# Sign-weight grouped attention, low-rank cross-attention and low-rank gated feed-forward

A Trainium2 kernel in raw Bass, and a series of changes to it. Each change is traced through the code, then its result is given.

Each engine runs its own program over the shared list `ORDER` and takes the steps that belong to it; semaphores, awaited through `Port.wait_ge`, order the engines against each other. In self-attention the tensor engine transposes signs of the weights, which the vector engine copies into `sW`, and multiplies them with the transposed tokens `hT`, and the scalar engine scales each query or key result row by `chan` into the high half of one of two `hl` buffers. Query and key weight rows are loaded by `"(i d) n -> d i n"`, with scales permuted to match through `sc_mixed`, so one SP DMA spreads the 128 rows of `hl` over four heads. Three such DMAs per step fill three 32-partition homes of `kst` or `qst` with high and low parts, and `stacked[s % 2]` counts them. The score matmuls wait on that count, and later phases do cross-attention and the feed-forward in the same style.

## The inputs

The reference program's inputs, by name, type and shape:

~~~text
x: float32 [8, 256, 1024]
ctx_4096: float32 [8, 256, 1024]
L0_attn_q_weight: float32 [1024, 1024]
L0_attn_q_scale: float32 [1024]
L0_attn_k_weight: float32 [256, 1024]
L0_attn_k_scale: float32 [256]
L0_attn_v_weight: float32 [256, 1024]
L0_attn_v_scale: float32 [256]
L0_attn_o_weight: float32 [1024, 1024]
L0_attn_o_scale: float32 [1024]
L0_xattn_Wq_d: float32 [1024, 128]
L0_xattn_W_qk: float32 [128, 1024]
L0_xattn_Wkv_d: float32 [1024, 64]
L0_xattn_Wv_u: float32 [64, 1024]
L0_ffn_U1: float32 [1024, 256]
L0_ffn_V1: float32 [256, 5504]
L0_ffn_U2: float32 [2752, 256]
L0_ffn_V2: float32 [256, 1024]
L0_ffn_b1: float32 [5504]
L0_ffn_b2: float32 [1024]
~~~

## The kernel

This version passes the check below. Parts that the changes do not touch are left out, as marked.

~~~python
from contextlib import ExitStack
import concourse.bass as bass
from concourse import mybir
F32 = mybir.dt.float32
F32R = mybir.dt.float32r
F16 = mybir.dt.float16
ALU = mybir.AluOpType
ACT = mybir.ActivationFunctionType
AX = mybir.AxisListType
BATCH, SEQ, D = 8, 256, 1024
P = 128
TOK = BATCH * SEQ
KB = D // P
GT = 512
NG = TOK // GT
TILES = GT // P
GB = GT // SEQ
QT = SEQ // P
HEADS, KV_HEADS = 32, 8
HD = D // HEADS
REP = HEADS // KV_HEADS
KVD = KV_HEADS * HD
KT = KVD // P
UH = GB * REP
XH, XD = 16, 64
XPAIRS = XH // 2
LQ = 128
XUH = GB * 2
INTER, RANK = 2752, 256
RB = RANK // P
FB = (INTER + P - 1) // P
FLAST = INTER - (FB - 1) * P
CB = 4
CHUNKS = (FB + CB - 1) // CB
LN_EPS = 1e-5
SIGN_EPS = 1e-8
PASSES = ((0, 0), (0, 1), (1, 0))
AHEAD = 3
SELF_UNITS = NG * KV_HEADS
SELF_HEADS = SELF_UNITS * UH
SELF_SETS = SELF_HEADS // REP
ON_SCALAR_SELF, ON_SCALAR_CROSS = (1, 4, 6), (1, 3, 5, 7)
QB, VB, OB = KB, KB + KT, KB + 2 * KT
NSC = OB + KB
# ... lines 45 to 116 left out
        def put(u, i, *piece, side=side):
            side.setdefault(u * UH + i, []).append(piece)
# ... lines 119 to 279 left out
ORDER = self_order() + [("phase", 2)] + cross_order() + [("phase", 3)] + ffn_order()
BANKED = {"scales": "scales_out", "sturn": "sevac", "turn": "split", "row_v": "row_v_out", "row_o": "row_o_out",
# ... lines 282 to 284 left out
CHUNKED = ("q", "down")
def bank_uses():
    free, count, out = [(0, None), (1, None)], [0, 0], {}
    back = {v: k for k, v in BANKED.items()}
    for step in ORDER:
        if step[0] in BANKED and not (step[0] in CHUNKED and step[-1]):
            b, giver = free.pop(0)
            key = step[1:-1] if step[0] in CHUNKED else step[1:]
            out[(BANKED[step[0]], *key)] = (b, count[b], giver)
            count[b] += 1
        elif step[0] in back:
            free.append((out[step][0], step))
    return out
def ordinals(*kinds):
    return {step: i for i, step in enumerate(s for s in ORDER if s[0] in kinds)}
# ... lines 300 to 320 left out
BANK_USE = bank_uses()
ROWS, ROWS_BEFORE = row_buffers()
SPLIT = ordinals("split")
NORM = ordinals("norm")
SIGN = ordinals("sign")
EVAC_SIGN = ordinals("sevac")
STACK = ordinals("k_out", "q_out")
XSTACK = ordinals("xq_out")
STORES = {}
# ... lines 330 to 334 left out
def set_of(n):
    return n // REP if n < SELF_HEADS else SELF_SETS + (n - SELF_HEADS) // 2
def unit_of(n):
    return n // UH if n < SELF_HEADS else SELF_UNITS + (n - SELF_HEADS) // XUH
class Port:
    def __init__(self, eng):
        self.eng, self.met = eng, {}
    def wait_ge(self, sem, value):
        if self.met.get(id(sem), 0) < value:
            self.eng.wait_ge(sem, value)
            self.met[id(sem)] = value
def as_f32(a):
    return a.bitcast(F32) if a.dtype == F32R else a
def build_program(nc, x, ctx_in, wq, qs, wk, ks, wv, vs, wo, os_, wq_d, w_qk, wkv_d, wv_u,
                  u1, v1, u2, v2, b1, b2, out):
    ctx = ExitStack()
    def sb(name, shape, dt, where=ctx):
        return where.enter_context(nc.sbuf_tensor(name, shape, dt))
    def semaphore(name):
        return ctx.enter_context(nc.semaphore(name))
    x1 = nc.dram_tensor("x1_scratch", [TOK, D], F32, kind="Internal").ap()
    x2 = nc.dram_tensor("x2_scratch", [TOK, D], F32, kind="Internal").ap()
    rows = lambda a, tile: a[tile * P:(tile + 1) * P, :]
    cols = lambda a, g, j: a[g * GT:(g + 1) * GT, j * P:(j + 1) * P].rearrange("(a p) n -> p a n", p=P)
    ident = sb("ident", [P, P], F32)
    neg_half = sb("neg_half", [P, 1], F32)
    row_tile = {"xin": [sb(f"xin{i}", [P, D], F32) for i in range(3)],
                "xres": [sb(f"x_res{i}", [P, D], F32) for i in range(2)]}
    bn = [sb(f"bn{i}", [P, 16], F32) for i in range(2)]
    attn_mem = ExitStack()
    ident16 = sb("ident16", [P, P], F16, attn_mem)
    ones = sb("ones", [P, P], F32, attn_mem)
    prob = [sb(f"prob{i}", [P, GT], F32, attn_mem) for i in range(3)]
    probT = [sb(f"probT{i}", [P, GT], F32, attn_mem) for i in range(6)]
    tmp = [sb(f"tmp{i}", [P, GT], F32, attn_mem) for i in range(2)]
    neg_max = [sb(f"neg_max{i}", [P, QT], F32, attn_mem) for i in range(4)]
    row_sums = [sb(f"row_sums{i}", [P, 4, REP], F32, attn_mem) for i in range(3)]
    mem = ExitStack()
    sW = sb("signs_qkv", [P, KB, D + 2 * KVD], F16, mem)
    sWo = sb("signs_o", [P, KB, D], F32R, mem)
    sc_rows = sb("scale_rows", [NSC, P], F32, mem)
    sc_mixed = tmp[0][0:NSC, 0:P]
    sc = sb("scale_cols", [P, NSC], F32, mem)
    abs_sum = sb("abs_sum", [P, NSC], F32, mem)
    s_mean = sb("s_mean", [P, NSC], F32, mem)
    chan = sb("channel_scale", [P, NSC], F32, mem)
    row_scale = {"v": sb("v_scale_all", [P, KVD], F32, mem), "o": sb("o_scale_all", [P, D], F32, mem)}
    sg = [sb(f"sign{i}", [P, D], F16, mem) for i in range(2)]
    hT = [sb("hT_hi", [P, KB, GT], F16, mem), sb("hT_lo", [P, KB, GT], F16, mem)]
    kst = sb("k_stack", [P, KV_HEADS, GT], F32R, mem)
    vall = sb("v_all", [P, TILES, KVD], F32, mem)
    hl = [sb(f"hi_lo{i}", [P, 2, GT], F32R, mem) for i in range(2)]
    qst = [sb(f"q_stack{i}", [P, REP, GT], F32R, mem) for i in range(2)]
    OT = [sb("attnT_hi", [P, KB, GT], F32R, mem), sb("attnT_lo", [P, KB, GT], F32R, mem)]
    r_all = sb("recip_all", [P, 4, REP, HD], F32, mem)
    R_sb = sb("recipT", [P, GT], F32, mem)
    OTn = sb("attnT", [P, GT], F32, mem)
# ... lines 392 to 418 left out
    u2s = [[sb(f"u2_{n}{i}", [P, RB, P], F32R, mem) for n in ("hi", "lo")] for i in range(3)]
    pT = [[sb(f"pT{i}_{n}", [P, RB, GT], F32R, mem) for n in ("hi", "lo")] for i in range(2)]
    inner = [sb(f"inner{i}", [P, GT], F32, mem) for i in range(2)]
    inner_hl = [sb(f"inner_hl{i}", [P, 2, GT], F32R, mem) for i in range(2)]
    zT = [sb(f"zT_{n}", [P, RB, GT], F32R, mem) for n in ("hi", "lo")]
    b1c = sb("b1_cols", [P, 2 * FB], F32, mem)
    b2_all = sb("b2_all", [P, D], F32, mem)
    mem.close()
    b1_rows = inner[1]
    bank = [ctx.enter_context(nc.psum_tensor(f"bank{i}", [P, GT], F32)) for i in range(8)]
    scores, turned, attn, proj = bank[0:3], bank[3:5], bank[5], bank[6:8]
    z_banks = bank[4:6]
    names = ("consts zeroed scale_landed scale_mixed scale_cols abs chan mean_dve sign sign_set diag row_set "
             "row_copied ln_stat ln_pow ln_done split_hi split_lo stack_hi stack_lo v_set "
             "scored maxed exped flipped valued recip recip_all recipT attn_out attn_hi attn_lo o_dve "
             "raw_qd raw_kvd raw_qk raw_vu raw_hi raw_lo cq_hi cq_lo ckv_hi ckv_lo xstack_hi xstack_lo "
             "xv_dve xv_act xrecip xcopied xnormed xadded "
             "u2_zero b1_zero b1_landed b1_set b2_landed u1_hi u1_lo p_hi p_lo v2_hi v2_lo "
             "iw_zero iw_hi iw_lo dw_hi dw_lo gate_up silu inner inner_hi inner_lo z_done z_hi z_lo y_dve").split()
    sem = {n: semaphore(n) for n in names}
    proj_full = [semaphore(f"proj{i}_full") for i in range(2)]
    evacuated = [semaphore(f"turned{i}_evacuated") for i in range(2)]
    landed = {"xin": [semaphore(f"xin{i}_landed") for i in range(3)],
              "xres": [semaphore(f"x_res{i}_landed") for i in range(2)]}
    stored = [semaphore(f"x_res{i}_stored") for i in range(2)]
    stacked = [semaphore(f"hi_lo{i}_stacked") for i in range(2)]
    xstacked = [semaphore(f"xhi_lo{i}_stacked") for i in range(2)]
    xg_landed = [semaphore(f"x_group{j}_landed") for j in range(XPAIRS)]
    x2_stored = [semaphore(f"x2_stored{j}") for j in range(XPAIRS)]
    iw_landed = [semaphore(f"inner_weights{c}_landed") for c in range(CHUNKS)]
    last_stored = [semaphore(f"last_out_stored{m}") for m in range(TILES)]
    def bank_of(*out_step):
        b, use, _ = BANK_USE[out_step]
        return proj[b], proj_full[b], use
    def copied_out(kind, *at):
        if kind == "scales_out":
            return sem["scale_cols"], 1
        if kind == "sevac":
            return sem["sign_set"], EVAC_SIGN[(kind, *at)] + 1
        if kind == "split":
            return sem["split_lo"], SPLIT[(kind, *at)] + 1
# ... lines 460 to 484 left out
    def bank_free(e, *out_step):
        giver = BANK_USE[out_step][2]
        if giver:
            e.wait_ge(*copied_out(*giver))
    def row_of(*load_step):
        ring, b, use = ROWS[load_step]
        return row_tile[ring][b], landed[ring][b], 16 * (use + 1)
    def released(load):
        if load[0] == "wload":
            return sem["sign"], SIGN["sign", load[1]] + 1
        if load[0] == "load":
            _, full, use = bank_of("split", *load[1:], 1)
            return full, use + 1
        if load[0] == "u1_load":
            return sem["u1_lo"], load[1] + 1
        if load[0] == "v2_load":
            return sem["v2_lo"], load[1] + 1
        return stored[ROWS[load][1]], 16 * STORES[load]
    def x1_ready(e, g):
        for m in range(TILES):
            e.wait_ge(*released(("o_load", g, m)))
    def turned_into(ph):
        return hT if ph == "x" else hT3 if ph == "z" else actT[ph]
    def group_turned(e, ph, g):
        e.wait_ge(sem["split_lo"], max(SPLIT["split", ph, g, m, 1] for m in range(TILES)) + 1)
    def turned_free(e, ph, g):
        if g:
            last_use = {"x": ("q_out", g - 1, KV_HEADS - 1), "y": ("lowq_out", g - 1), "c": ("lowkv_out", g - 1),
                        "z": ("down_out", g - 1, RB - 1)}[ph]
            _, full, use = bank_of(*last_use)
            e.wait_ge(full, use + 1)
    def sums_of(n):
        U = unit_of(n)
        i = n % UH if n < SELF_HEADS else (n - SELF_HEADS) % XUH
        b, r = divmod(i, REP if n < SELF_HEADS else 2)
        return [row_sums[U % 3][:, b * QT + a, r:r + 1] for a in range(QT)]
    def self_unit(U):
        return divmod(U, KV_HEADS)
    def cross_unit(U):
        return divmod(U - SELF_UNITS, XPAIRS)
    def first_head(U):
        return U * UH if U < SELF_UNITS else SELF_HEADS + (U - SELF_UNITS) * XUH
    def weight_rows(idx):
        if idx < VB:
            tile = rows(wq, idx) if idx < QB else rows(wk, idx - QB)
            return tile.rearrange("(i d) n -> d i n", d=HD)
        if idx < OB:
            return rows(wv, idx - VB)
        return rows(wo, idx - OB)
    def sign_home(idx):
        return sWo[:, :, (idx - OB) * P:(idx - OB + 1) * P] if idx >= OB else sW[:, :, idx * P:(idx + 1) * P]
    def inner_gu(f, n):
        return v1_all[:, :, :, f * P:f * P + n].rearrange("p r s n -> p s r n")
    ROW_FIRST = {"v": (VB, KT), "o": (OB, KB)}
    row_numbers = {("v", 0): 0, ("o", 0): 1, ("o", 1): 2}
    diag_first = {("v", 0): 0, ("o", 0): KT, ("o", 1): KT + 4}
    def tensor_program(e):
        pe = e.eng
        for kind, *at in ORDER:
            if kind == "scales":
                J, full, use = bank_of("scales_out")
                e.wait_ge(sem["consts"], 3)
                e.wait_ge(sem["scale_landed"], 64)
                pe.transpose(J[:, 0:NSC], sc_rows[:, :], ident[0:NSC, 0:NSC])
                e.wait_ge(sem["scale_mixed"], 1)
                pe.transpose(J[:, NSC:2 * NSC], sc_mixed[:, :], ident[0:NSC, 0:NSC]).then_inc(full, 1)
            elif kind == "sturn":
                J, full, use = bank_of("sevac", *at)
                J16 = J[:, :].bitcast(F16)
                src = sg[SIGN["sign", at[0]] % 2]
                e.wait_ge(sem["consts"], 3)
                e.wait_ge(sem["sign"], SIGN["sign", at[0]] + 1)
                bank_free(e, "sevac", *at)
                for kb in range(KB):
                    t = pe.transpose(J16[:, kb * P:(kb + 1) * P], src[:, kb * P:(kb + 1) * P], ident16[:, :])
                t.then_inc(full, 1)
            elif kind == "turn":
                ph, g, m, half = at
# ... lines 563 to 569 left out
                for i in range(4):
                    kb = 4 * half + i
                    t = pe.transpose(J[:, i * P:(i + 1) * P], src[:, kb * P:(kb + 1) * P], ident[:, :])
                t.then_inc(full, 1)
            elif kind in ("row_v", "row_o"):
                which = kind[-1]
                J, full, use = bank_of(kind + "_out", *at)
                n = min(4, ROW_FIRST[which][1])
                e.wait_ge(sem["consts"], 4)
                bank_free(e, kind + "_out", *at)
                for i in range(n):
                    d = diag_first[which, at[0]] + i
                    e.wait_ge(sem["diag"], d + 1)
                    t = pe.matmul(J[:, i * P:(i + 1) * P], ones[:, :], tmp[d % 2][:, 0:P], start=True, stop=True)
                    t.then_inc(full, 1) if i == n - 1 else t.then_inc(sem["row_set"], 1)
            elif kind == "k":
                g, kt = at
                J, full, use = bank_of("k_out", g, kt)
                group_turned(e, "x", g)
                e.wait_ge(sem["sign_set"], EVAC_SIGN["sevac", QB + kt] + 1)
                bank_free(e, "k_out", g, kt)
                for kb in range(KB):
# ... lines 592 to 595 left out
            elif kind == "v":
                g, pair = at
                J, full, use = bank_of("v_out", g, pair)
                group_turned(e, "x", g)
                e.wait_ge(sem["sign_set"], EVAC_SIGN["sevac", VB + 1] + 1)
                bank_free(e, "v_out", g, pair)
                for i in range(2):
                    m = 2 * pair + i
                    for kb in range(KB):
                        for p in range(2):
                            t = pe.matmul(J[:, i * KVD:(i + 1) * KVD], hT[p][:, kb, m * P:(m + 1) * P],
                                          sW[:, kb, D + KVD:D + 2 * KVD],
                                          start=kb == 0 and p == 0, stop=kb == KB - 1 and p == 1)
                t.then_inc(full, 1)
            elif kind == "q":
                g, tq, kb = at
                J, full, use = bank_of("q_out", g, tq)
                if kb == 0:
                    group_turned(e, "x", g)
                    e.wait_ge(sem["sign_set"], EVAC_SIGN["sevac", tq] + 1)
                    bank_free(e, "q_out", g, tq)
                for p in range(2):
                    t = pe.matmul(J[:, :], sW[:, kb, tq * P:(tq + 1) * P], hT[p][:, kb, :],
                                  start=kb == 0 and p == 0, stop=kb == KB - 1 and p == 1)
                if kb == KB - 1:
                    t.then_inc(full, 1)
            elif kind == "score" and at[0] < SELF_HEADS:
                n = at[0]
                U = unit_of(n)
                g, tq = self_unit(U)
                b, r = divmod(n % UH, REP)
                S = scores[n % 3]
                for step in (("q_out", g, tq), ("k_out", g, tq // (P // HD))):
                    s = STACK[step]
                    e.wait_ge(stacked[s % 2], 48 * (s // 2 + 1))
                e.wait_ge(sem["zeroed"], 3)
                if n > 2:
                    e.wait_ge(sem["exped"], n - 2)
                for a in range(QT):
                    t = pe.matmul(S[:, a * SEQ:(a + 1) * SEQ],
                                  qst[U % 2][:, r, b * SEQ + a * P:b * SEQ + (a + 1) * P],
                                  kst[:, tq, b * SEQ:(b + 1) * SEQ], start=True, stop=True)
                t.then_inc(sem["scored"], 1)
            elif kind == "score":
                n = at[0]
                U = unit_of(n)
                g, j = cross_unit(U)
                b, r = divmod((n - SELF_HEADS) % XUH, 2)
                S = scores[n % 3]
# ... lines 645 to 648 left out
                for a in range(QT):
                    for p in range(2):
                        t = pe.matmul(S[:, a * SEQ:(a + 1) * SEQ],
                                      xst[s % 3][:, r, b * SEQ + a * P:b * SEQ + (a + 1) * P],
                                      ckv[g % 2][:, p, b * SEQ:(b + 1) * SEQ], start=p == 0, stop=p == 1)
                t.then_inc(sem["scored"], 1)
            elif kind == "flip":
# ... lines 656 to 658 left out
                e.wait_ge(evacuated[n % 2], n // 2)
                for kt in range(QT):
                    for qt in range(QT):
                        t = pe.transpose(T[:, kt * SEQ + qt * P:kt * SEQ + (qt + 1) * P],
                                         Pb[:, qt * SEQ + kt * P:qt * SEQ + (kt + 1) * P], ident[:, :])
                t.then_inc(sem["flipped"], 1)
            elif kind == "values" and at[0] < SELF_SETS:
# ... lines 666 to 698 left out
            elif kind == "fin":
                U = at[0]
# ... lines 701 to 707 left out
            elif kind == "o":
                g, i = at
                m, n = divmod(i, 2)
                J, full, use = bank_of("o_out", g, i)
                e.wait_ge(sem["sign_set"], NSC)
                e.wait_ge(sem["attn_lo"], KV_HEADS * (g + 1))
                bank_free(e, "o_out", g, i)
# ... lines 715 to 752 left out
            elif kind == "xfin":
                U = at[0]
# ... lines 755 to 760 left out
            elif kind == "b1":
                J, full, use = bank_of("b1_out")
                e.wait_ge(sem["b1_landed"], 64)
                bank_free(e, "b1_out")
                pe.transpose(J[:, 0:2 * FB], b1_rows[0:2 * FB, 0:P], ident[0:2 * FB, 0:2 * FB]).then_inc(full, 1)
            elif kind == "down":
                g, r, c = at
# ... lines 768 to 778 left out
            elif kind == "gu":
                g, f = at
                W = g * FB + f
                e.wait_ge(sem["iw_lo"], W + 1)
                e.wait_ge(sem["p_lo"], RB * (g + 1))
                for s in range(2):
                    G = bank[(2 * W + s) % 4]
# ... lines 786 to 792 left out
            elif kind == "z":
                g, f = at
                W = g * FB + f
# ... lines 796 to 817 left out
    def scalar_program(e):
        act = e.eng
        for kind, *at in ORDER:
            if kind == "abs":
                idx = at[0]
                k = SIGN["sign", idx]
                w, land, count = row_of("wload", idx)
                e.wait_ge(land, count)
                if k > 1:
                    before = [s for s in SIGN if SIGN[s] == k - 2][0]
                    _, full, use = bank_of("sevac", before[1])
                    e.wait_ge(full, use + 1)
                act.activation(sg[k % 2][:, :], w[:, :], ACT.Abs, accum_out=abs_sum[:, idx:idx + 1]).then_inc(
                    sem["abs"], 1)
            elif kind == "sign":
                idx = at[0]
                k = SIGN["sign", idx]
                w, land, count = row_of("wload", idx)
                e.wait_ge(sem["abs"], k + 1)
                act.activation(sg[k % 2][:, :], w[:, :], ACT.Sign).then_inc(sem["sign"], 1)
            elif kind == "split":
                ph, g, m, half = at
                J, full, use = bank_of("split", *at)
                hi = turned_into(ph)[0][:, 4 * half:4 * half + 4, m * P:(m + 1) * P]
                turned_free(e, ph, g)
                e.wait_ge(full, use + 1)
                act.activation(hi, J[:, :].rearrange("p (k n) -> p k n", k=4), ACT.Copy).then_inc(sem["split_hi"], 1)
            elif kind in ("k_out", "q_out"):
                J, full, use = bank_of(kind, *at)
                s = STACK[(kind, *at)]
                idx = at[1] + (QB if kind == "k_out" else 0)
                e.wait_ge(full, use + 1)
                e.wait_ge(sem["chan"], SIGN["sign", idx] + 1)
                if s > 1:
                    e.wait_ge(stacked[s % 2], 48 * (s // 2))
                act.activation(hl[s % 2][:, 0, :], J[:, :], ACT.Copy, scale=chan[:, idx:idx + 1]).then_inc(
                    sem["stack_hi"], 1)
            elif kind == "exp":
                n = at[0]
                U = unit_of(n)
                S, Pb, mx = scores[n % 3], prob[n % 3], neg_max[n % 4]
                if n == first_head(U) and U > 2:
                    if U - 3 < SELF_UNITS:
                        e.wait_ge(sem["recip_all"], U - 2)
                    else:
                        e.wait_ge(sem["xrecip"], U - 2 - SELF_UNITS)
                e.wait_ge(sem["maxed"], n + 1)
# ... lines 865 to 877 left out
            elif kind == "fin_out":
                U = at[0]
# ... lines 880 to 913 left out
            elif kind == "xcopy":
                U = at[0]
# ... lines 916 to 932 left out
            elif kind == "iw":
                g, f = at
                W = g * FB + f
# ... lines 936 to 942 left out
            elif kind == "dw":
                g, f = at
                W = g * FB + f
# ... lines 946 to 952 left out
            elif kind == "gu":
                g, f = at
                W = g * FB + f
# ... lines 956 to 973 left out
    def iw_total(c):
        return 16 * (3 if (c + 1) * CB * P <= INTER else 4)
    def phase_done(e, phase):
        if phase == 2:
            e.wait_ge(sem["attn_lo"], SELF_UNITS)
            e.wait_ge(sem["attn_out"], SELF_UNITS)
            e.wait_ge(sem["o_dve"], 2 * 2 * TILES * NG)
            e.wait_ge(sem["valued"], SELF_SETS)
        else:
            e.wait_ge(sem["xadded"], NG * XPAIRS)
            e.wait_ge(sem["xnormed"], NG * XPAIRS)
            for j in range(XPAIRS):
                e.wait_ge(x2_stored[j], 16 * NG)
    def vector_program(e):
        dve = e.eng
        for kind, *at in ORDER:
            if kind == "scales":
                e.wait_ge(sem["scale_landed"], 64)
                dve.tensor_copy(sc_mixed[:, :].rearrange("p (d i) -> p d i", d=HD),
                                sc_rows[:, :].rearrange("p (i d) -> p d i", d=HD)).then_inc(sem["scale_mixed"], 1)
            elif kind == "scales_out":
                J, full, use = bank_of("scales_out")
                e.wait_ge(full, use + 1)
                dve.tensor_copy(sc[:, 0:VB], J[:, NSC:NSC + VB])
                dve.tensor_copy(sc[:, VB:NSC], J[:, VB:NSC]).then_inc(sem["scale_cols"], 1)
            elif kind == "abs":
                idx = at[0]
                k = SIGN["sign", idx]
                c = slice(idx, idx + 1)
                e.wait_ge(sem["abs"], k + 1)
                dve.tensor_scalar(s_mean[:, c], abs_sum[:, c], 1.0 / D, SIGN_EPS, ALU.mult, ALU.max).then_inc(
                    sem["mean_dve"], 1)
                e.wait_ge(sem["mean_dve"], k + 1)
                e.wait_ge(sem["scale_cols"], 1)
                dve.scalar_tensor_tensor(chan[:, c], s_mean[:, c], HD ** -0.5 if idx < QB else 1.0, sc[:, c],
                                         ALU.mult, ALU.mult).then_inc(sem["chan"], 1)
            elif kind == "sevac":
                J, full, use = bank_of("sevac", *at)
                e.wait_ge(full, use + 1)
                t = dve.tensor_copy(sign_home(at[0]), J[:, :].bitcast(F16).rearrange("p (k n) -> p k n", k=KB))
                t.then_inc(sem["sign_set"], 1)
            elif kind == "norm":
                k = NORM[(kind, *at)]
# ... lines 1017 to 1036 left out
            elif kind in ("row_v", "row_o"):
                which = kind[-1]
                first, n = ROW_FIRST[which]
                for i in range(min(4, n)):
                    idx = first + 4 * at[0] + i
                    d = diag_first[which, at[0]] + i
                    e.wait_ge(sem["chan"], SIGN["sign", idx] + 1)
                    e.wait_ge(sem["consts"], 3)
                    if which == "o" and i < 2:
                        _, full, use = bank_of("row_o_out" if at[0] else "row_v_out", 0)
                        e.wait_ge(full, use + 1)
                    elif which == "o":
                        e.wait_ge(sem["row_set"], 1 + 3 * at[0] + i - 1)
                    dve.tensor_scalar(tmp[d % 2][:, 0:P], ident[:, :], chan[:, idx:idx + 1], None,
                                      ALU.mult).then_inc(sem["diag"], 1)
            elif kind in ("row_v_out", "row_o_out"):
                which = kind[4]
# ... lines 1054 to 1090 left out
            elif kind == "end":
                U = at[0]
# ... lines 1093 to 1095 left out
            elif kind == "fin_out":
                U = at[0]
# ... lines 1098 to 1162 left out
            elif kind == "xend":
                U = at[0]
                V = U - SELF_UNITS
# ... lines 1166 to 1169 left out
            elif kind == "xfin_out":
                U = at[0]
                V = U - SELF_UNITS
# ... lines 1173 to 1206 left out
            elif kind == "dw":
                g, f = at
                W = g * FB + f
# ... lines 1210 to 1212 left out
            elif kind == "gu":
                g, f = at
                W = g * FB + f
# ... lines 1216 to 1243 left out
    def gpsimd_program(e):
        pool = e.eng
        pool.memset(ident[:, :], 0.0).then_inc(sem["consts"], 1)
        e.wait_ge(sem["consts"], 1)
        pool.affine_select(out=ident[:, :], in_=ident[:, :], compare_op=ALU.not_equal, fill=1.0, base=0,
                           pattern=[[-1, P]], channel_multiplier=1).then_inc(sem["consts"], 1)
        e.wait_ge(sem["consts"], 2)
        pool.tensor_copy(ident16[:, :], ident[:, :]).then_inc(sem["consts"], 1)
        pool.memset(ones[:, :], 1.0).then_inc(sem["consts"], 1)
        pool.memset(neg_half[:, :], -0.5).then_inc(sem["consts"], 1)
        for kind, *at in ORDER:
            if kind == "zero":
                for a in (kst, *qst):
                    pool.memset(a[:, :, :].bitcast(F32), 0.0).then_inc(sem["zeroed"], 1)
            elif kind == "norm":
                k = NORM[(kind, *at)]
                buf, land, count = row_of("load", *at)
                st = bn[k % 2]
                e.wait_ge(sem["ln_stat"], 3 * k + 3)
                e.wait_ge(sem["consts"], 5)
                pool.tensor_tensor(st[:, 15:16], st[:, 14:15], neg_half[:, :], ALU.pow).then_inc(sem["ln_pow"], 1)
                e.wait_ge(sem["ln_pow"], k + 1)
                pool.tensor_scalar(buf[:, :], buf[:, :], st[:, 12:13], st[:, 15:16], ALU.add, ALU.mult).then_inc(
                    sem["ln_done"], 1)
            elif kind == "end":
                U = at[0]
# ... lines 1270 to 1278 left out
            elif kind == "fin_out":
                U = at[0]
# ... lines 1281 to 1309 left out
            elif kind == "xfin_out":
                U = at[0]
# ... lines 1312 to 1327 left out
            elif kind == "iw":
                g, f = at
                W = g * FB + f
# ... lines 1331 to 1340 left out
    def sync_program(e):
        sp = e.eng
        reload = []
        for kind, *at in ORDER:
            if kind == "scales":
                for src, n, to in ((qs, KB, 0), (ks, KT, QB), (vs, KT, VB), (os_, KB, OB)):
                    sp.dma_start(sc_rows[to:to + n, :], src.rearrange("(a b) -> a b", b=P)).then_inc(
                        sem["scale_landed"], 16)
            elif kind in ("wload", "load", "o_load", "u1_load", "v2_load", "y_load"):
# ... lines 1350 to 1353 left out
                if kind == "wload":
                    sp.dma_start(buf[:, :], weight_rows(at[0])).then_inc(land, 16)
                elif kind == "load":
                    ph, g, m = at
# ... lines 1358 to 1362 left out
                    src = {"x": x, "y": x1, "c": ctx_in, "z": x2}[ph]
                    sp.dma_start(buf[:, :], rows(src, g * TILES + m)).then_inc(land, 16)
                elif kind == "o_load":
                    sp.dma_start(buf[:, :], rows(x, at[0] * TILES + at[1])).then_inc(land, 16)
                elif kind == "u1_load":
                    i = at[0]
                    sp.dma_start(buf[:, :].rearrange("p (k n) -> p k n", k=4),
                                 u1[i * 4 * P:(i + 1) * 4 * P, :].rearrange("(k p) n -> p k n", p=P)).then_inc(land, 16)
                elif kind == "v2_load":
                    sp.dma_start(buf[:, :], rows(v2, at[0])).then_inc(land, 16)
                else:
                    for j in range(XPAIRS):
                        e.wait_ge(x2_stored[j], 16 * (at[0] + 1))
                    sp.dma_start(buf[:, :], rows(x2, at[0] * TILES + at[1])).then_inc(land, 16)
            elif kind == "k_out":
                g, kt = at
                s = STACK[(kind, *at)]
                b = hl[s % 2]
                e.wait_ge(sem["zeroed"], 3)
                if g:
                    e.wait_ge(sem["scored"], g * KV_HEADS * UH)
                for part, homes in ((0, (0, 1)), (1, (2,))):
                    e.wait_ge(sem["stack_hi"] if part == 0 else sem["stack_lo"], s + 1)
                    for a in homes:
                        sp.dma_start(kst[a * HD:(a + 1) * HD, kt * (P // HD):(kt + 1) * (P // HD), :].bitcast(F32),
                                     b[:, part, :].bitcast(F32)).then_inc(stacked[s % 2], 16)
            elif kind == "q_out":
                g, tq = at
                U = g * KV_HEADS + tq
                s = STACK[(kind, *at)]
                b = hl[s % 2]
                e.wait_ge(sem["zeroed"], 3)
                if U > 1:
                    e.wait_ge(sem["scored"], (U - 1) * UH)
                for part, homes in ((0, (0, 2)), (1, (1,))):
                    e.wait_ge(sem["stack_hi"] if part == 0 else sem["stack_lo"], s + 1)
                    for a in homes:
                        sp.dma_start(qst[U % 2][a * HD:(a + 1) * HD, :, :].bitcast(F32),
                                     b[:, part, :].bitcast(F32)).then_inc(stacked[s % 2], 16)
            elif kind == "o_out" and at[1] % 2:
                g, i = at
                j = g * 2 * TILES + i
                _, b, _ = ROWS["o_load", g, i // 2]
                e.wait_ge(sem["o_dve"], 2 * j + 2)
                sp.dma_start(rows(x1, g * TILES + i // 2), row_tile["xres"][b][:, :]).then_inc(stored[b], 16)
            elif kind == "phase":
                phase_done(e, at[0])
            elif kind == "raw_load":
                sp.dma_start(raw_qd, wq_d.rearrange("(k p) n -> p k n", p=P)).then_inc(sem["raw_qd"], 16)
                sp.dma_start(raw_kvd, wkv_d.rearrange("(k p) n -> p k n", p=P)).then_inc(sem["raw_kvd"], 16)
                sp.dma_start(xg[:, 2, :], w_qk).then_inc(sem["raw_qk"], 16)
                sp.dma_start(xg[0:XD, 3, :], wv_u).then_inc(sem["raw_vu"], 16)
                sp.dma_start(xg[XD:P, 3, :], wv_u).then_inc(sem["raw_vu"], 16)
            elif kind == "xg_load":
                g, j = at
                e.wait_ge(sem["raw_lo"], 5)
                x1_ready(e, g)
                sp.dma_start(xg[:, :, j * P:(j + 1) * P], cols(x1, g, j)).then_inc(xg_landed[j], 16)
            elif kind == "xq_out":
                g, j = at
                s = XSTACK[(kind, *at)]
                b, st = xhl[s % 2], xst[s % 3]
                if s > 2:
                    e.wait_ge(sem["scored"], SELF_HEADS + (s - 2) * XUH)
                for part in range(2):
                    e.wait_ge(sem["xstack_hi"] if part == 0 else sem["xstack_lo"], s + 1)
                    for r in range(2):
                        sp.dma_start(st[part * XD:(part + 1) * XD, r, :].bitcast(F32),
                                     b[r * XD:(r + 1) * XD, part, :].bitcast(F32)).then_inc(xstacked[s % 2], 16)
            elif kind == "xfin_out":
                U = at[0]
                g, j = cross_unit(U)
                e.wait_ge(sem["xadded"], U - SELF_UNITS + 1)
                sp.dma_start(cols(x2, g, j), xg[:, :, j * P:(j + 1) * P]).then_inc(x2_stored[j], 16)
                for rg, rj in reload:
                    e.wait_ge(x2_stored[rj], 16 * rg)
                    x1_ready(e, rg)
                    sp.dma_start(xg[:, :, rj * P:(rj + 1) * P], cols(x1, rg, rj)).then_inc(xg_landed[rj], 16)
                reload = [(g + 1, j)] if g + 1 < NG else []
            elif kind == "iw_load":
# ... lines 1443 to 1451 left out
                if f1 * P < c1:
                    e.wait_ge(sem["u2_zero"], 1)
                    sp.dma_start(u2_all[0:FLAST, FB - 1, :], u2[f1 * P:c1, :]).then_inc(iw_landed[c], 16)
            elif kind == "b1_load":
                e.wait_ge(sem["b1_zero"], 1)
# ... lines 1457 to 1463 left out
            elif kind == "b2_load":
                sp.dma_start(b2_all[:, :], b2.rearrange("(o n) -> o n", o=1).to_broadcast([P, D])).then_inc(
                    sem["b2_landed"], 16)
            elif kind == "y_out" and at[1] % 2:
# ... lines 1468 to 1472 left out
                if g == NG - 1:
                    sp.dma_start(rows(out, g * TILES + m), buf[:, :]).then_inc(last_stored[m], 16)
                else:
                    sp.dma_start(rows(out, g * TILES + m), buf[:, :]).then_inc(stored[ROWS["y_load", g, m][1]], 16)
        for b in range(2):
            e.wait_ge(stored[b], 16 * max(STORES[s] for s in STORES if ROWS[s][1] == b and s[:2] != ("y_load", NG - 1)))
# ... lines 1479 to 1482 left out
        def _(eng):
            sync_program(Port(eng))
        @block.tensor
        def _(eng):
            tensor_program(Port(eng))
        @block.scalar
        def _(eng):
            scalar_program(Port(eng))
        @block.vector
        def _(eng):
            vector_program(Port(eng))
        @block.gpsimd
        def _(eng):
            gpsimd_program(Port(eng))
    ctx.close()
_INS = ["x", "ctx_4096", "L0_attn_q_weight", "L0_attn_q_scale", "L0_attn_k_weight", "L0_attn_k_scale",
# ... lines 1499 to 1501 left out
def kernel(**inputs):
# ... lines 1503 to 1507 left out
    for name in _INS:
# ... lines 1509 to 1512 left out
        args.append(nc.dram_tensor(f"in_{name}", a.shape, mybir.dt.from_np(a.dtype), kind="ExternalInput").ap())
    args.append(nc.dram_tensor("out", (TOK, D), F32, kind="ExternalOutput").ap())
# ... lines 1515 to 1518 left out
~~~

## The check

Each version is built for the chip and then run in the instruction-level simulator with its race detector on. The run must end, and the outputs must be finite and agree with the reference within bounds. A version can fail by a data race (a PSUM bank conflict among them), a semaphore race, a deadlock, NaN or inf, wrong values, a read of memory that it has not written, or a refusal by the build. The simulator fills memory that was never written with NaN and refuses most reads of bytes that still belong to an earlier tile.

## Change 1, to the kernel above

~~~diff
--- before.py
+++ after.py
@@ -373,7 +373,6 @@
     sW = sb("signs_qkv", [P, KB, D + 2 * KVD], F16, mem)
     sWo = sb("signs_o", [P, KB, D], F32R, mem)
     sc_rows = sb("scale_rows", [NSC, P], F32, mem)
-    sc_mixed = tmp[0][0:NSC, 0:P]
     sc = sb("scale_cols", [P, NSC], F32, mem)
     abs_sum = sb("abs_sum", [P, NSC], F32, mem)
     s_mean = sb("s_mean", [P, NSC], F32, mem)
@@ -428,7 +427,7 @@
     bank = [ctx.enter_context(nc.psum_tensor(f"bank{i}", [P, GT], F32)) for i in range(8)]
     scores, turned, attn, proj = bank[0:3], bank[3:5], bank[5], bank[6:8]
     z_banks = bank[4:6]
-    names = ("consts zeroed scale_landed scale_mixed scale_cols abs chan mean_dve sign sign_set diag row_set "
+    names = ("consts zeroed scale_landed scale_cols abs chan mean_dve sign sign_set diag row_set "
              "row_copied ln_stat ln_pow ln_done split_hi split_lo stack_hi stack_lo v_set "
              "scored maxed exped flipped valued recip recip_all recipT attn_out attn_hi attn_lo o_dve "
              "raw_qd raw_kvd raw_qk raw_vu raw_hi raw_lo cq_hi cq_lo ckv_hi ckv_lo xstack_hi xstack_lo "
@@ -525,9 +524,10 @@
     def first_head(U):
         return U * UH if U < SELF_UNITS else SELF_HEADS + (U - SELF_UNITS) * XUH
     def weight_rows(idx):
+        if idx < QB:
+            return rows(wq, idx)
         if idx < VB:
-            tile = rows(wq, idx) if idx < QB else rows(wk, idx - QB)
-            return tile.rearrange("(i d) n -> d i n", d=HD)
+            return rows(wk, idx - QB)
         if idx < OB:
             return rows(wv, idx - VB)
         return rows(wo, idx - OB)
@@ -545,9 +545,7 @@
                 J, full, use = bank_of("scales_out")
                 e.wait_ge(sem["consts"], 3)
                 e.wait_ge(sem["scale_landed"], 64)
-                pe.transpose(J[:, 0:NSC], sc_rows[:, :], ident[0:NSC, 0:NSC])
-                e.wait_ge(sem["scale_mixed"], 1)
-                pe.transpose(J[:, NSC:2 * NSC], sc_mixed[:, :], ident[0:NSC, 0:NSC]).then_inc(full, 1)
+                pe.transpose(J[:, 0:NSC], sc_rows[:, :], ident[0:NSC, 0:NSC]).then_inc(full, 1)
             elif kind == "sturn":
                 J, full, use = bank_of("sevac", *at)
                 J16 = J[:, :].bitcast(F16)
@@ -849,7 +847,7 @@
                 e.wait_ge(full, use + 1)
                 e.wait_ge(sem["chan"], SIGN["sign", idx] + 1)
                 if s > 1:
-                    e.wait_ge(stacked[s % 2], 48 * (s // 2))
+                    e.wait_ge(stacked[s % 2], 192 * (s // 2))
                 act.activation(hl[s % 2][:, 0, :], J[:, :], ACT.Copy, scale=chan[:, idx:idx + 1]).then_inc(
                     sem["stack_hi"], 1)
             elif kind == "exp":
@@ -987,15 +985,10 @@
     def vector_program(e):
         dve = e.eng
         for kind, *at in ORDER:
-            if kind == "scales":
-                e.wait_ge(sem["scale_landed"], 64)
-                dve.tensor_copy(sc_mixed[:, :].rearrange("p (d i) -> p d i", d=HD),
-                                sc_rows[:, :].rearrange("p (i d) -> p d i", d=HD)).then_inc(sem["scale_mixed"], 1)
-            elif kind == "scales_out":
+            if kind == "scales_out":
                 J, full, use = bank_of("scales_out")
                 e.wait_ge(full, use + 1)
-                dve.tensor_copy(sc[:, 0:VB], J[:, NSC:NSC + VB])
-                dve.tensor_copy(sc[:, VB:NSC], J[:, VB:NSC]).then_inc(sem["scale_cols"], 1)
+                dve.tensor_copy(sc[:, :], J[:, 0:NSC]).then_inc(sem["scale_cols"], 1)
             elif kind == "abs":
                 idx = at[0]
                 k = SIGN["sign", idx]
@@ -1384,8 +1377,9 @@
                 for part, homes in ((0, (0, 1)), (1, (2,))):
                     e.wait_ge(sem["stack_hi"] if part == 0 else sem["stack_lo"], s + 1)
                     for a in homes:
-                        sp.dma_start(kst[a * HD:(a + 1) * HD, kt * (P // HD):(kt + 1) * (P // HD), :].bitcast(F32),
-                                     b[:, part, :].bitcast(F32)).then_inc(stacked[s % 2], 16)
+                        for i in range(P // HD):
+                            sp.dma_start(kst[a * HD:(a + 1) * HD, kt * (P // HD) + i, :].bitcast(F32),
+                                         b[i * HD:(i + 1) * HD, part, :].bitcast(F32)).then_inc(stacked[s % 2], 16)
             elif kind == "q_out":
                 g, tq = at
                 U = g * KV_HEADS + tq
@@ -1397,8 +1391,9 @@
                 for part, homes in ((0, (0, 2)), (1, (1,))):
                     e.wait_ge(sem["stack_hi"] if part == 0 else sem["stack_lo"], s + 1)
                     for a in homes:
-                        sp.dma_start(qst[U % 2][a * HD:(a + 1) * HD, :, :].bitcast(F32),
-                                     b[:, part, :].bitcast(F32)).then_inc(stacked[s % 2], 16)
+                        for i in range(REP):
+                            sp.dma_start(qst[U % 2][a * HD:(a + 1) * HD, i, :].bitcast(F32),
+                                         b[i * HD:(i + 1) * HD, part, :].bitcast(F32)).then_inc(stacked[s % 2], 16)
             elif kind == "o_out" and at[1] % 2:
                 g, i = at
                 j = g * 2 * TILES + i
~~~

The change loads query and key weight rows in their stored order, drops `sc_mixed` and `scale_mixed`, and fills `kst` and `qst` with one DMA per head and home. Two things are to be checked: whether the count on `stacked` awaited by the score step covers every DMA into `qst` and `kst`, and whether the columns of `sc` follow the channel order of `weight_rows`.

For `k_out`, SP walks `((0, (0, 1)), (1, (2,)))`, three homes, with `P // HD` = 4 slices in each: 12 DMAs. For `q_out` it issues 3 × `REP` = 12. Each adds 16 to `stacked[s % 2]`, so one step adds 192. The scalar engine awaits `192 * (s // 2)`, but the score step still awaits `48 * (s // 2 + 1)`.

At s = 0 or 1 that is 48, a quarter of the step's total. The Trainium skill's DMA page states that completion is not FIFO per issuing engine, so 48 names no particular transfers. Even taken in issue order, three DMAs fill only home 0 for three heads. The matmul reads `qst[U % 2][:, r, ...]` and `kst[:, tq, ...]` across all homes while the rest may still be being written.

The scales agree: `sc_rows[idx, p]` is transposed once to `sc[p, idx]`, and `rows(wq, idx)` or `rows(wk, idx - QB)` puts that same channel on partition p. The score step's wait on `stacked` is therefore a race.

Verdict: it fails with a semaphore race.

Result: the version failed with a semaphore race.

~~~text
SemaphoreRace: PE (I-1587) waits for semaphore $187 hi_lo1_stacked >= 48, which can be met by SP (I-93) (incremented it to 16), SP (I-94) (incremented it to 32), SP (I-95) (incremented it to 48) and also by SP (I-103) (incremented it to 160), SP (I-104) (incremented it to 176), SP (I-105) (incremented it to 192): on hardware the wait may pass after either.
~~~

## Change 2, to the kernel above

~~~diff
--- before.py
+++ after.py
@@ -373,7 +373,6 @@
     sW = sb("signs_qkv", [P, KB, D + 2 * KVD], F16, mem)
     sWo = sb("signs_o", [P, KB, D], F32R, mem)
     sc_rows = sb("scale_rows", [NSC, P], F32, mem)
-    sc_mixed = tmp[0][0:NSC, 0:P]
     sc = sb("scale_cols", [P, NSC], F32, mem)
     abs_sum = sb("abs_sum", [P, NSC], F32, mem)
     s_mean = sb("s_mean", [P, NSC], F32, mem)
@@ -428,7 +427,7 @@
     bank = [ctx.enter_context(nc.psum_tensor(f"bank{i}", [P, GT], F32)) for i in range(8)]
     scores, turned, attn, proj = bank[0:3], bank[3:5], bank[5], bank[6:8]
     z_banks = bank[4:6]
-    names = ("consts zeroed scale_landed scale_mixed scale_cols abs chan mean_dve sign sign_set diag row_set "
+    names = ("consts zeroed scale_landed scale_cols abs chan mean_dve sign sign_set diag row_set "
              "row_copied ln_stat ln_pow ln_done split_hi split_lo stack_hi stack_lo v_set "
              "scored maxed exped flipped valued recip recip_all recipT attn_out attn_hi attn_lo o_dve "
              "raw_qd raw_kvd raw_qk raw_vu raw_hi raw_lo cq_hi cq_lo ckv_hi ckv_lo xstack_hi xstack_lo "
@@ -525,9 +524,10 @@
     def first_head(U):
         return U * UH if U < SELF_UNITS else SELF_HEADS + (U - SELF_UNITS) * XUH
     def weight_rows(idx):
+        if idx < QB:
+            return rows(wq, idx)
         if idx < VB:
-            tile = rows(wq, idx) if idx < QB else rows(wk, idx - QB)
-            return tile.rearrange("(i d) n -> d i n", d=HD)
+            return rows(wk, idx - QB)
         if idx < OB:
             return rows(wv, idx - VB)
         return rows(wo, idx - OB)
@@ -545,9 +545,7 @@
                 J, full, use = bank_of("scales_out")
                 e.wait_ge(sem["consts"], 3)
                 e.wait_ge(sem["scale_landed"], 64)
-                pe.transpose(J[:, 0:NSC], sc_rows[:, :], ident[0:NSC, 0:NSC])
-                e.wait_ge(sem["scale_mixed"], 1)
-                pe.transpose(J[:, NSC:2 * NSC], sc_mixed[:, :], ident[0:NSC, 0:NSC]).then_inc(full, 1)
+                pe.transpose(J[:, 0:NSC], sc_rows[:, :], ident[0:NSC, 0:NSC]).then_inc(full, 1)
             elif kind == "sturn":
                 J, full, use = bank_of("sevac", *at)
                 J16 = J[:, :].bitcast(F16)
@@ -627,7 +625,7 @@
                 S = scores[n % 3]
                 for step in (("q_out", g, tq), ("k_out", g, tq // (P // HD))):
                     s = STACK[step]
-                    e.wait_ge(stacked[s % 2], 48 * (s // 2 + 1))
+                    e.wait_ge(stacked[s % 2], 192 * (s // 2 + 1))
                 e.wait_ge(sem["zeroed"], 3)
                 if n > 2:
                     e.wait_ge(sem["exped"], n - 2)
@@ -849,7 +847,7 @@
                 e.wait_ge(full, use + 1)
                 e.wait_ge(sem["chan"], SIGN["sign", idx] + 1)
                 if s > 1:
-                    e.wait_ge(stacked[s % 2], 48 * (s // 2))
+                    e.wait_ge(stacked[s % 2], 192 * (s // 2))
                 act.activation(hl[s % 2][:, 0, :], J[:, :], ACT.Copy, scale=chan[:, idx:idx + 1]).then_inc(
                     sem["stack_hi"], 1)
             elif kind == "exp":
@@ -987,15 +985,10 @@
     def vector_program(e):
         dve = e.eng
         for kind, *at in ORDER:
-            if kind == "scales":
-                e.wait_ge(sem["scale_landed"], 64)
-                dve.tensor_copy(sc_mixed[:, :].rearrange("p (d i) -> p d i", d=HD),
-                                sc_rows[:, :].rearrange("p (i d) -> p d i", d=HD)).then_inc(sem["scale_mixed"], 1)
-            elif kind == "scales_out":
+            if kind == "scales_out":
                 J, full, use = bank_of("scales_out")
                 e.wait_ge(full, use + 1)
-                dve.tensor_copy(sc[:, 0:VB], J[:, NSC:NSC + VB])
-                dve.tensor_copy(sc[:, VB:NSC], J[:, VB:NSC]).then_inc(sem["scale_cols"], 1)
+                dve.tensor_copy(sc[:, :], J[:, 0:NSC]).then_inc(sem["scale_cols"], 1)
             elif kind == "abs":
                 idx = at[0]
                 k = SIGN["sign", idx]
@@ -1384,8 +1377,9 @@
                 for part, homes in ((0, (0, 1)), (1, (2,))):
                     e.wait_ge(sem["stack_hi"] if part == 0 else sem["stack_lo"], s + 1)
                     for a in homes:
-                        sp.dma_start(kst[a * HD:(a + 1) * HD, kt * (P // HD):(kt + 1) * (P // HD), :].bitcast(F32),
-                                     b[:, part, :].bitcast(F32)).then_inc(stacked[s % 2], 16)
+                        for i in range(P // HD):
+                            sp.dma_start(kst[a * HD:(a + 1) * HD, kt * (P // HD) + i, :].bitcast(F32),
+                                         b[i * HD:(i + 1) * HD, part, :].bitcast(F32)).then_inc(stacked[s % 2], 16)
             elif kind == "q_out":
                 g, tq = at
                 U = g * KV_HEADS + tq
@@ -1397,8 +1391,9 @@
                 for part, homes in ((0, (0, 2)), (1, (1,))):
                     e.wait_ge(sem["stack_hi"] if part == 0 else sem["stack_lo"], s + 1)
                     for a in homes:
-                        sp.dma_start(qst[U % 2][a * HD:(a + 1) * HD, :, :].bitcast(F32),
-                                     b[:, part, :].bitcast(F32)).then_inc(stacked[s % 2], 16)
+                        for i in range(REP):
+                            sp.dma_start(qst[U % 2][a * HD:(a + 1) * HD, i, :].bitcast(F32),
+                                         b[i * HD:(i + 1) * HD, part, :].bitcast(F32)).then_inc(stacked[s % 2], 16)
             elif kind == "o_out" and at[1] % 2:
                 g, i = at
                 j = g * 2 * TILES + i
~~~

The change loads query and key rows in stored order, removes `sc_mixed`, stacks `kst` and `qst` with one DMA per head and home, and sets both `stacked` waits to multiples of 192. Two things are to be checked: whether each stack step raises `stacked` by exactly 192, and whether the slices of `hl` hold the channels of the heads they fill.

Both stacking branches visit three homes, two for part 0 and one for part 1. `k_out` issues `P // HD` = 4 DMAs per home and `q_out` issues `REP` = 4, so each step makes 12 DMAs of 16, which is 192. Step s is number `s // 2 + 1` on its buffer, so the score step's count covers all transfers through s, and the scalar engine's `192 * (s // 2)` covers all through s - 2. SP issues step s + 2 only once `stack_hi` reaches s + 3, and the scalar engine gives that increment after its own wait for `192 * (s // 2 + 1)`. No later DMA can fill an earlier count.

`rows(wq, idx)` puts channel `idx * P + p` on partition p, and the sign transposes and matmul carry it to row p of `J` and `hl`. Rows `i * HD` to `(i + 1) * HD` are thus one head, sent to `qst[..., i, :]` or `kst[..., kt * 4 + i, :]`. The single transpose of `sc_rows` gives `sc[p, idx]` the scale of that same channel.

Verdict: it passes the check.

Result: the version passed the check.

## Change 3, on top of change 2

~~~diff
--- before.py
+++ after.py
@@ -847,7 +847,7 @@
                 e.wait_ge(full, use + 1)
                 e.wait_ge(sem["chan"], SIGN["sign", idx] + 1)
                 if s > 1:
-                    e.wait_ge(stacked[s % 2], 192 * (s // 2))
+                    e.wait_ge(stacked[s % 2], 48 * (s // 2))
                 act.activation(hl[s % 2][:, 0, :], J[:, :], ACT.Copy, scale=chan[:, idx:idx + 1]).then_inc(
                     sem["stack_hi"], 1)
             elif kind == "exp":
~~~

The change sets the scalar engine's wait on `stacked`, before it writes `hl[s % 2][:, 0, :]`, to `48 * (s // 2)`. Two things are to be checked: whether that count is reached only after every DMA reading the buffer's previous contents has finished, and whether the score step's `192 * (s // 2 + 1)` matches the increments that the stacking DMAs make.

Step s stacks out of `hl[s % 2]` with 3 homes × 4 slices = 12 DMAs, each adding 16 to `stacked[s % 2]`: 192 per step. Eight of them read `b[..., 0, :]`, the half that `act.activation(hl[s % 2][:, 0, :], ...)` overwrites two steps later. At s = 2 the scalar engine now awaits `48 * (s // 2)` = 48, while step 0 alone raises `stacked[0]` to 192.

A count of 48 equals three DMAs out of twelve. The Trainium skill's DMA page says transfers sharing a semaphore can fill each other's count and need not complete in issue order, so the wait can pass after different sets of them. The scalar engine can then write step 2's rows into `hl[0]` while step 0's transfers still read it, and `kst` or `qst` can receive the wrong rows.

The score step's `192 * (s // 2 + 1)` equals the increments through step s. That match does not protect the source buffer: the scalar engine's wait on `stacked` is a semaphore race.

Verdict: it fails with a semaphore race.

Result: the version failed with a semaphore race.

~~~text
SemaphoreRace: Activation (I-11261) waits for semaphore $186 hi_lo0_stacked >= 48, which can be met by SP (I-79) (incremented it to 16), SP (I-80) (incremented it to 32), SP (I-81) (incremented it to 48) and also by SP (I-89) (incremented it to 160), SP (I-90) (incremented it to 176), SP (I-91) (incremented it to 192): on hardware the wait may pass after either.
~~~
